# A change to a kernel

A Trainium2 kernel in raw Bass. Each change is traced through the code before it is run; then its result is given, and at the end why.

## The inputs

From the reference program:

~~~python
kernel_name = 'mk_adaln_d1_jaxref_r8_71baa8'
_drawn_inputs = setup_inputs
def setup_inputs(seed: int=0):
    np.random.seed(seed)
    _w = jnp.asarray
    def _L0_attn_setup():
        import jax, jax.numpy as jnp
        import numpy as np
        HIDDEN = 256
        KEY = 256
        EPS = 1e-05
        key = jax.random.key(seed)
        k1, k2, k3 = jax.random.split(key, 3)
        B, S = (4, 256)
        x = jax.random.normal(k1, (B, S, HIDDEN), dtype=jnp.float32)
        bq = 1.0 / np.sqrt(HIDDEN)
        qkv = jax.random.uniform(k2, (HIDDEN, KEY * 3), minval=-bq, maxval=bq, dtype=jnp.float32)
        bo = 1.0 / np.sqrt(KEY)
        o_proj = jax.random.uniform(k3, (KEY, HIDDEN), minval=-bo, maxval=bo, dtype=jnp.float32)
        gamma = jnp.ones((HIDDEN,), dtype=jnp.float32)
        beta = jnp.zeros((HIDDEN,), dtype=jnp.float32)
        return {'x': x, 'qkv': qkv, 'o_proj': o_proj, 'gamma': gamma, 'beta': beta}
    _L0_attn_in = _L0_attn_setup()
    def _L0_ffn_setup():
        import jax, jax.numpy as jnp
        import numpy as np
        TOP_K = 4
        key = jax.random.key(seed)
        ks = jax.random.split(key, 8)
        B, S, D, E, H, HS = (2, 256, 256, 16, 128, 512)
        scaled = lambda k, shape, fan: jax.random.normal(k, shape, jnp.float32) * fan ** (-0.5)
        return {'x': jax.random.normal(ks[0], (B, S, D), jnp.float32), 'w_router': scaled(ks[1], (D, E), D), 'we1': scaled(ks[2], (E, D, H), D), 'we3': scaled(ks[3], (E, D, H), D), 'we2': scaled(ks[4], (E, H, D), H), 'ws1': scaled(ks[5], (D, HS), D), 'ws3': scaled(ks[6], (D, HS), D), 'ws2': scaled(ks[7], (HS, D), HS)}
    _L0_ffn_in = _L0_ffn_setup()
    _L0_c = _w((lambda *s: np.random.randn(*s).astype(np.float32) * 0.05)(2, 256))
    _L0_wmod = _w((lambda *s: np.random.randn(*s).astype(np.float32) * 0.05)(256, 6 * 256) * 256 ** (-0.5))
    _d = {'L0_attn_x': _L0_attn_in['x'], 'L0_attn_qkv': _L0_attn_in['qkv'], 'L0_attn_o_proj': _L0_attn_in['o_proj'], 'L0_attn_gamma': _L0_attn_in['gamma'], 'L0_attn_beta': _L0_attn_in['beta'], 'L0_ffn_w_router': _L0_ffn_in['w_router'], 'L0_ffn_we1': _L0_ffn_in['we1'], 'L0_ffn_we3': _L0_ffn_in['we3'], 'L0_ffn_we2': _L0_ffn_in['we2'], 'L0_ffn_ws1': _L0_ffn_in['ws1'], 'L0_ffn_ws3': _L0_ffn_in['ws3'], 'L0_ffn_ws2': _L0_ffn_in['ws2'], 'L0_c': _L0_c, 'L0_wmod': _L0_wmod}
    _x0 = _d['L0_attn_x']
    _d['L0_attn_x'] = jax.random.normal(jax.random.fold_in(jax.random.key(seed), 1), (2, 1024, 256), dtype=_x0.dtype)
    del _x0
    return _d
def setup_inputs(seed=0):
    import zlib
    import numpy as np
    out = dict(_drawn_inputs(seed))
    spreads = {'L0_attn_gamma': (1.0, 0.6), 'L0_attn_beta': (0.0, 0.8)}
    factors = {'L0_attn_qkv': 5.127,
     'L0_attn_o_proj': 5.288,
     'L0_ffn_w_router': 3.585,
     'L0_ffn_we1': 3.366,
     'L0_ffn_we3': 3.273,
     'L0_ffn_we2': 3.227,
     'L0_ffn_ws1': 7.321,
     'L0_ffn_ws3': 6.899,
     'L0_ffn_ws2': 6.845}
    for name, (base, spread) in spreads.items():
        noise = np.random.default_rng([zlib.crc32(name.encode()), seed]).standard_normal(out[name].shape)
        drawn = base * np.exp(spread * noise) if base else spread * noise
        out[name] = jnp.asarray(drawn.astype(out[name].dtype))
    for name, factor in factors.items():
        out[name] = (out[name] * factor).astype(out[name].dtype)
    return out
~~~

## The kernel

This version passes the check below. Parts that the changes do not touch are left out, as marked.

~~~python
from contextlib import ExitStack
import concourse.bass as bass
from concourse import mybir
F32 = mybir.dt.float32
F32R = mybir.dt.float32r
I32 = mybir.dt.int32
U32 = mybir.dt.uint32
ALU = mybir.AluOpType
ACT = mybir.ActivationFunctionType
AX = mybir.AxisListType
PE_ENGINE, SP_ENGINE, DVE_ENGINE = mybir.EngineType.PE, mybir.EngineType.SP, mybir.EngineType.DVE
P = 128
D = 256
DC = D // P
B, S = 2, 1024
T = B * S
NT = S // P
TILES = B * NT
# ... lines 19 to 22 left out
SH = HS // H
EX = SH + E
TB = 512
NB = T // TB
BT = TB // P
# ... lines 28 to 39 left out
ORDER = (0, 1, 2, 3, 4, 5, 8, 6, 9, 7, 10, 11, 12, 13, 14, 15)
AT = tuple(ORDER.index(tile) for tile in range(TILES))
# ... lines 42 to 52 left out
NPAIR = NTL // 2
UNITS_SH = NB * SH
RING = 4
Y_ROWS = T * (TOPK + 1) + 2 * RING * P
LOADS = ((7, 12), (0, 4), (4, 7), (12, 16))
LOAD_OF = {e: n for n, (first, end) in enumerate(LOADS) for e in range(first, end)}
def tiles_of(n):
    return range(1 if n == NPAIR - 1 else 2)
def loads_of(n):
    return sum(len(tiles_of(m)) for m in range(n % RING, n + 1, RING))
def products(n):
    return sum(1 + len(tiles_of(m)) for m in range(n + 1))
OWN = 6
RINGED = NPAIR - OWN
def own_loads():
    return sum(len(tiles_of(n)) for n in range(RINGED, NPAIR))
OWN_BEHIND = {5 + 3 * m: RINGED + m for m in range(OWN)}
# ... lines 70 to 75 stand in the diff
def end_of_place(k, b):
    if k < TOPK - 1 or GROUP_OF[b] == NG - 1:
        return k
    return TOPK + GROUP_OF[b]
ADDED_AHEAD = {NPAIR - 3: NB - 1, NPAIR - 2: 0, NPAIR - 1: 1}
def slot_of(tile):
    if tile < NT:
        return tile
    return tile if tile < NT + BT else tile - NT - BT
UNITS_OF = [index // BT + 1 for index in (index_of(t) for t in range(TILES))]
UNITS = sum(UNITS_OF)
def units_of(t):
    first, i = sum(UNITS_OF[:t]), index_of(t)
# ... lines 89 to 92 left out
def token_runs():
    runs = []
    for t, tile in enumerate(ORDER):
# ... lines 96 to 114 left out
for _group in (g for s in range(FIRST, LAST + 2) for g in norms_of(s)):
    _count = len(set(POWERS.values())) + 1
# ... lines 117 to 120 left out
UNITS_FIRST = 12
QUERY_FIRST = {1: 3, 2: 3, 3: 1}
def adaln_block(nc, x, qkv, o_proj, gamma, beta, w_router, we1, we3, we2, ws1, ws3, ws2, c_in, wmod, out):
# ... lines 124 to 126 left out
    with ctx:
# ... lines 128 to 133 left out
        def at(name, where, shape, dt=F32):
            return nc.alloc_sbuf_tensor_at(name, list(shape), dt, offset=ORIGIN + 4 * where)
# ... lines 136 to 159 left out
        rows_c = at("rows_c", SCR + 512, [B * DC, P])
        rows_gb = at("rows_gb", SCR + 640, [2 * DC, P])
        mask_raw = at("mask_raw", SCR + 1280, [P, P])
        RP = A + 12800
        rpool = at("rpool", RP, [P, Bq + 17408 - RP], F32R)
        w_hi_r = at("w_hi_routed", Bq + 3072, [P, E, WX], F32R)
        act_g = at("act_g", Bq + 15360, [P, 2, TB])
        act_t = at("act_t", Bq + 15360, [P, TAIL, TB])
        act_kept = at("act_kept", C + 2048, [P, TB])
        gated = at("gated", Bq + 16384, [P, BT, D])
        def unit(n):
            if n < UNITS_FIRST:
                return 2 * (n % 2), act_g[:, n % 2, :]
            if n == UNITS_FIRST:
                return 0, act_kept[:]
            m = (n - UNITS_FIRST) % TAIL
            return (0, 2, 6)[m], act_t[:, m, :]
        def before_unit(n):
            if n < UNITS_FIRST:
                return n - 2
            return max(n - TAIL, UNITS_FIRST - 1)
        h2T_hi = at("h2T_hi", C, [P, NB, DC, TB], F32R)
        h2T_lo = at("h2T_lo", C + 4096, [P, NB, DC, TB], F32R)
        xT_hi = at("xT_hi", C, [P, 2, 2, DC, P], F32R)
        gT_hi = at("gT_hi", C + 1024, [P, 2, 2, P], F32R)
        r_silu = at("r_silu", C + 1536, [P, 2, 2, H])
        xT_lo = at("xT_lo", C + 4096, [P, 2, 2, DC, P], F32R)
        gT_lo = at("gT_lo", C + 5120, [P, 2, 2, P], F32R)
        r_g = at("r_g", C + 5632, [P, 2, 2, H])
        x1 = at("x1", X1, [P, TILES, D])
        hrow = at("hrow", HR, [P, TILES, ROW])
        hrow_i = hrow[:].bitcast(I32)
        empty = at("empty", HR + (TILES - 1) * ROW, [P, ROW])
        xs = at("xs", HR, [P, RING, 2, ROW])
        xs_own = [at(f"xs_own{n}", where, [P, ROW]) for n, where in enumerate(
# ... lines 195 to 198 left out
        y_in = [at(f"y_in{k}", where, [P, TILES, D]) for k, where in enumerate(
# ... lines 200 to 202 left out
        ident = sb("ident", [P, P])
# ... lines 204 to 211 left out
        earlier = sb("earlier", [P, P])
# ... lines 213 to 255 left out
        def r_part(at_, n):
            return rpool[:, at_:at_ + n]
# ... lines 258 to 272 left out
        def vq(v0, q0, t):
            at = v_at(v0, ORDER[t])
            apart = q0 + t % 2 * D - at
            return r_part(at, 2 * apart).rearrange("p (two x) -> p two x", two=2)[:, :, 0:D]
# ... lines 277 to 283 left out
        ps = ctx.enter_context(nc.psum_tensor("ps", [P, 8, BANK], F32))
# ... lines 285 to 292 left out
        def pv_side(t, at_, n):
            bank = Y1 if t == TILES - 1 else 2 * (t % 2) + 1
            return ps[:, bank, at_:at_ + n]
# ... lines 296 to 300 left out
        s_out = sem("out_stored")
# ... lines 302 to 312 left out
        tl = {n: sem("t_" + n) for n in (
            "bn1", "stat1", "u", "h", "bn2", "stat2", "xlo", "negmax", "vqlo", "ptlo", "rinv", "x1", "bn3", "stat3",
# ... lines 315 to 333 left out
        s_ab, s_y, s_silu, s_g, s_gated, s_shared = (sem(n) for n in (
# ... lines 335 to 338 left out
        s_rxT, s_rxhi, s_rxlo, s_rgu, s_rsilu, s_rg, s_rgT, s_rghi, s_rglo, s_rdown, s_ry = (sem("r_" + n) for n in (
            "xT", "xhi", "xlo", "gate_up", "silu", "g", "gT", "ghi", "glo", "down", "y"))
        s_yin = [[sem(f"y_in{k}_{b}") for b in range(NB)] for k in (1, 2, 3)]
        s_mark_const, s_marks = sem("mark_const"), sem("marks")
        s_sum, s_scaled, s_done = sem("sums"), sem("rows_scaled"), sem("tiles_done")
        x_t = x.rearrange("b (i p) d -> b i p d", p=P)
        out_t = out.rearrange("b (i p) d -> (b i) p d", p=P)
        def load_routed(eng, first, end, sem_):
            for c in range(DC):
                rows = slice(c * P, (c + 1) * P)
                for w, to in ((we1, w1_at(c)), (we3, w3_at(c))):
                    eng.dma_start(w_raw_r[:, first:end, to:to + H],
# ... lines 351 to 365 left out
        def whole(b):
            return [m[:, b * BT:(b + 1) * BT, :] for m in y_in]
        block = ctx.enter_context(nc.Block())
        @block.sync
        def _(sp):
# ... lines 371 to 398 left out
            for c in range(DC):
                rows = slice(c * P, (c + 1) * P)
# ... lines 401 to 413 left out
            for n, (first, end) in enumerate(LOADS):
# ... lines 415 to 431 left out
            def load_rows(n, of, loaded):
                for i in tiles_of(n):
                    row = sp.snap(of[i], min_val=0, max_val=XG_ROWS - P)
                    sp.dma_start(rows_of(n)[i], xg[bass.ds(row, P), :]).then_inc(loaded, 16)
            for n in range(RINGED):
# ... lines 437 to 445 left out
                if n in OWN_BEHIND:
                    m = OWN_BEHIND[n]
                    sp.load(own_place, places[0:1, 2 * m:2 * m + 2])
                    if m == RINGED:
                        sp.wait_ge(s_y, UNITS_FIRST)
                        sp.wait_ge(s_shared, UNITS_FIRST // SH)
                    load_rows(m, own_place, s_own)
            for k in range(TOPK):
                for b in (3, 0, 1, 2) if k < TOPK - 1 else range(NB):
                    if b == 3 or k == TOPK - 1:
                        for r in range(RING):
                            sp.wait_ge(s_back[r], counts[end_of_place(k, b), r])
                    first = (1 + k) * T + b * TB
                    sp.dma_start(whole(b)[k], yb[first:first + TB, :].rearrange("(p t) d -> p t d", t=BT)
                                 ).then_inc(s_yin[max(k, 1) - 1][b], 16)
            for b in range(NB - 1):
# ... lines 462 to 474 stand in the diff
            nc.gpsimd.memset(ident[:], 1.0).then_inc(s_const, 1)
            nc.gpsimd.memset(mask_raw[:], 0.0).then_inc(s_const, 1)
            nc.gpsimd.memset(minus_half[:], -0.5).then_inc(s_const, 1)
            pool.wait_ge(s_const, 3)
            pool.wait_ge(s_eps, 1)
            nc.gpsimd.affine_select(out=ident[:], in_=ident[:], compare_op=ALU.is_equal, fill=0.0, base=0,
                                    pattern=[[-1, P]], channel_multiplier=1).then_inc(s_const, 1)
            nc.gpsimd.affine_select(out=mask_raw[:], in_=mask_raw[:], compare_op=ALU.is_ge, fill=MASKED,
                                    base=0, pattern=[[-1, P]], channel_multiplier=1).then_inc(s_const, 1)
            nc.gpsimd.memset(empty[:], 0.0).then_inc(s_empty, 1)
            def router_constants():
                nc.gpsimd.memset(ones[:], 1.0).then_inc(s_ones2, 1)
                nc.gpsimd.memset(earlier[:], 1.0).then_inc(s_ones2, 1)
# ... lines 488 to 506 left out
            def inverse_std(group):
                (n, t), count = group[0], POWERS[group[0]]
                norms, j = slice(n - 1, group[-1][0]), place_of(n, t)
# ... lines 510 to 513 left out
                nc.gpsimd.tensor_tensor(v, mv[:, norms, j, 1], eps[:].broadcast_to(wide), ALU.add).then_inc(s_veps, 1)
# ... lines 515 to 518 left out
            def mean_shift(n, t):
                j = place_of(n, t)
                inverted(pool, n, t)
                nc.gpsimd.tensor_scalar(shift[:, n - 1, t % 4:t % 4 + 1], mv[:, n - 1, j, 0:1],
                                        rstd[:, n - 1, j:j + 1], -1.0, ALU.mult, ALU.mult
                                        ).then_inc(tl[f"shift{n}"], 1)
            def residual(t):
# ... lines 526 to 528 left out
                mine = x1[:, ORDER[t], :]
                nc.gpsimd.tensor_tensor(mine, h[:, t % 2, :], mod_a[:, row_of(t), 2 * D:3 * D], ALU.mult
                                        ).then_inc(tl["rmul"], 1)
                done(pool, "rmul", t)
                nc.gpsimd.tensor_tensor(mine, mine, x_in[:, t % 4, :], ALU.add
# ... lines 534 to 547 left out
            for s in range(FIRST, LAST + 2):
                if -3 < s < 0:
                    residual(s + 3)
                for m, group in enumerate(norms_of(s)):
# ... lines 552 to 581 left out
        def _(act):
# ... lines 583 to 602 left out
            nc.scalar.activation(ident_r[:], ident[:], ACT.Copy).then_inc(s_constr, 1)
# ... lines 604 to 638 left out
            def silu_step(n):
# ... lines 640 to 643 left out
                elif n != UNITS_FIRST:
                    act.wait_ge(s_y, before_unit(n) + 1)
                if n == UNITS_FIRST + 1:
                    act.wait_ge(s_shared, UNITS_FIRST // SH)
# ... lines 648 to 651 left out
            def norm2(t):
# ... lines 653 to 656 left out
                nc.scalar.activation(hrow[:, t, 0:D], x1[:, ORDER[t], :], ACT.Identity, scale=rstd[:, 2, j:j + 1],
# ... lines 658 to 682 left out
            for s in range(FIRST, LAST + 1):
# ... lines 684 to 735 left out
                if 0 <= t < TILES:
# ... lines 737 to 746 left out
                    else:
                        nc.scalar.activation(vq(V_HI, Q_HI, t), ps[:, Y1, :].rearrange("p (two x) -> p two x", two=2),
# ... lines 749 to 758 left out
                if s - 1 in RANKED_AT and s < LAST:
                    router_exp(RANKED_AT.index(s - 1))
# ... lines 761 to 772 left out
            for n in range(2, UNITS_FIRST):
# ... lines 774 to 804 left out
            silu_step(UNITS_FIRST)
# ... lines 806 to 817 left out
            for n in range(UNITS_FIRST + 1, UNITS_SH):
                silu_step(n)
        @block.vector
        def _(dve):
# ... lines 822 to 825 left out
            def modulation1(b):
                dve.wait_ge(s_mod1_mm, b + 1)
                nc.vector.tensor_copy(mod_a[:, b, 0:D], ps[:, b, 0:D]).then_inc(s_mod1, 1)
                nc.vector.tensor_scalar(mod_a[:, b, D:2 * D], ps[:, b, D:2 * D], 1.0, None, ALU.add
                                        ).then_inc(s_mod1, 1)
            gates = [0]
            def gate(dst, src, tmp):
# ... lines 833 to 835 left out
                then(nc.vector.tensor_scalar(tmp, src, 0.0, 2.0, ALU.is_ge, ALU.mult))
                if src is not dst:
                    then(nc.vector.tensor_scalar(dst, src, -1.0, GATE_FLOOR, ALU.mult, ALU.max))
# ... lines 839 to 841 left out
                else:
                    dve.wait_ge(s_gt, gates[0])
                    then(nc.vector.scalar_tensor_tensor(out=dst, in0=dst, scalar=-1.0, in1=dst, op0=ALU.mult,
# ... lines 845 to 848 left out
                return nc.vector.scalar_tensor_tensor(out=dst, in0=tmp, scalar=-1.0, in1=dst, op0=ALU.add,
                                                      op1=ALU.mult)
# ... lines 851 to 859 left out
            def wvo_gate(b):
                dve.wait_ge(s_wvo_raw, 1)
                dve.wait_ge(s_ga, b + 1)
                for c in range(DC):
                    last = nc.vector.tensor_tensor(wT_sb[:, b, c, :], wT_sb[:, 2, c, :], mod_a[:, b, 2 * D:3 * D],
                                                   ALU.mult)
# ... lines 866 to 870 left out
            def modulation2():
                dve.wait_ge(s_cols_mm, 1)
                for half in range(2):
                    for c in range(DC):
                        src = ps[:, 4, (half * DC + c) * B:(half * DC + c + 1) * B]
                        last = nc.vector.tensor_scalar(mod_cols[:, :, half, c], src, float(half), None, ALU.add)
# ... lines 877 to 894 left out
            def vq_lo(t):
# ... lines 896 to 904 left out
                nc.vector.tensor_tensor(vq(V_LO, Q_LO, t), ps[:, Y1, :].rearrange("p (two x) -> p two x", two=2),
                                        vq(V_HI, Q_HI, t).bitcast(F32), ALU.subtract).then_inc(tl["vqlo"], 1)
            def norm2_lo(t):
                b, j = divmod(ORDER[t], BT)
                done(dve, "hhi", t)
                tok = slice(j * P, (j + 1) * P)
# ... lines 911 to 929 left out
            def route_choose(g):
                mine = lg[:, g % 2]
# ... lines 932 to 934 left out
                for t in range(BT):
                    link(nc.vector.max(top8[:, t, :], mine[:, t, :]))
                settle()
                nc.vector.tensor_tensor(cw[:], mine, top8[:, :, 0:1].broadcast_to(full), ALU.subtract
                                        ).then_inc(s_shifted, 1)
                fourth = top8[:, :, TOPK - 1:TOPK].broadcast_to(full)
                link(nc.vector.tensor_tensor(above[:], mine, fourth, ALU.is_gt))
                link(nc.vector.tensor_tensor(chosen[:], mine, fourth, ALU.is_equal))
                settle()
                link(nc.vector.tensor_reduce(need[:], above[:], AX.X, ALU.add))
                link(nc.vector.tensor_tensor_scan(flat(nth), flat(reset_e), flat(chosen), 0.0, ALU.mult, ALU.add))
                settle()
                link(nc.vector.tensor_scalar(need[:], need[:], -1.0, float(TOPK), ALU.mult, ALU.add))
# ... lines 948 to 950 left out
                link(nc.vector.tensor_tensor(chosen[:], chosen[:], nth[:], ALU.mult))
                settle()
                nc.vector.tensor_tensor(chosen[:], chosen[:], above[:], ALU.add).then_inc(s_chosen, 1)
            def route_count(g):
                dve.wait_ge(s_chosen, g + 1)
                link(nc.vector.tensor_tensor_scan(flat(nth), flat(reset_e), flat(chosen), 0.0, ALU.mult, ALU.add))
                link(nc.vector.tensor_reduce(in_group[:], chosen[:].rearrange("p t e -> p e t"), AX.X, ALU.add))
                settle()
                link(nc.vector.tensor_tensor(picked[:], nth[:], chosen[:], ALU.mult))
                nc.vector.tensor_tensor(carry[:, g + 1, :], carry[:, g, :], in_group[:, :, 0], ALU.add
                                        ).then_inc(s_carry, 1)
                dve.wait_ge(s_carry, g + 1)
            def rank_read(g):
# ... lines 964 to 967 left out
                nc.vector.tensor_tensor(above[:], src.rearrange("p (t e) -> p t e", e=E),
                                        region[:].rearrange("p (t e) -> p t e", t=1).broadcast_to(full), ALU.add
                                        ).then_inc(s_rank_read, 1)
            def route_slots(g):
                tiles = slice(g * BT, (g + 1) * BT)
                def end_of(m, i):
                    return m[:, tiles, D:ROW].rearrange("p t (e two) -> p t e two", two=2)[:, :, :, i]
                link(nc.vector.scalar_tensor_tensor(
                    out=end_of(hrow_i, 0), in0=nth[:], scalar=float(T),
                    in1=tok_at[:, tiles].rearrange("p (t e) -> p t e", e=1).broadcast_to(full),
                    op0=ALU.mult, op1=ALU.add))
                dve.wait_ge(s_rexp, g + 1)
                link(nc.vector.tensor_tensor(cw[:], cw[:], chosen[:], ALU.mult))
                settle()
                link(nc.vector.tensor_reduce(total[:], cw[:], AX.X, ALU.add))
                dve.wait_ge(s_rank_read, g + 1)
                for k in range(TOPK):
                    link(nc.vector.scalar_tensor_tensor(out=matched[:, k, :], in0=flat(picked), scalar=float(k + 1),
                                                        in1=flat(above), op0=ALU.is_equal, op1=ALU.mult))
# ... lines 987 to 989 left out
                link(nc.vector.scalar_tensor_tensor(out=end_of(hrow, 1), in0=cw[:], scalar=TOPK / (TOPK + 1.0),
                                                    in1=total[:].broadcast_to(full), op0=ALU.mult, op1=ALU.mult))
                settle()
                with nc.allow_low_precision(reason="whole numbers, one of each sum is not nought"):
                    nc.vector.tensor_reduce(slot_u[:, tiles, :].rearrange("p t k -> p k t"),
                                            matched[:].rearrange("p k (t e) -> p k t e", e=E), AX.X, ALU.add
                                            ).then_inc(s_slots, 1)
            def route_places():
# ... lines 998 to 1006 left out
                link(nc.vector.tensor_reduce(tiles_of.rearrange("p (e m) -> p e m", m=1), over[:], AX.X, ALU.add))
# ... lines 1008 to 1010 left out
                link(nc.vector.tensor_tensor_scan(upto, ones[:, 0:E], tiles_of, 0.0, ALU.mult, ALU.add))
# ... lines 1012 to 1017 left out
                link(nc.vector.tensor_reduce(tv[:, 0:1], past, AX.X, ALU.add))
                settle()
                link(nc.vector.tensor_tensor(a1, own, from_, ALU.mult))
                link(nc.vector.tensor_tensor(a2, own, count, ALU.mult))
                settle()
                link(nc.vector.tensor_reduce(tv[:, 1:2], a1, AX.X, ALU.add))
                link(nc.vector.tensor_reduce(tv[:, 2:3], a2, AX.X, ALU.add))
                settle()
                link(nc.vector.tensor_scalar(tv[:, 3:4], lane[:], tv[:, 1:2], float(P), ALU.subtract, ALU.mult))
# ... lines 1027 to 1030 left out
                link(nc.vector.tensor_scalar(tv[:, 7:8], tv[:, 6:7], 2.0, float(D), ALU.mult, ALU.add))
# ... lines 1032 to 1034 left out
                link(nc.vector.scalar_tensor_tensor(out=tv[:, 5:6], in0=tv[:, 0:1], scalar=float(CAP), in1=tv[:, 4:5],
                                                    op0=ALU.mult, op1=ALU.add))
                nc.vector.tensor_tensor(tv[:, 8:9], tv[:, 3:4], tv[:, 4:5], ALU.subtract).then_inc(s_tv, 1)
            def route_marks():
# ... lines 1039 to 1045 left out
                link(nc.vector.tensor_reduce(last_tile[:, TOPK:ENDS, :], begun_of, AX.X, ALU.add))
                settle()
                link(nc.vector.tensor_scalar(last_tile[:, TOPK:ENDS, 0], last_tile[:, TOPK:ENDS, 0],
                                             tb[:, 3, E - 1:E], None, ALU.add))
                settle()
                dve.wait_ge(s_mark_const, 1 + RING)
                for first, end in ((0, TOPK), (TOPK, ENDS)):
# ... lines 1053 to 1058 left out
                    link(nc.vector.tensor_reduce(passed[:, first:end, :],
                                                 begun.rearrange("p (k r n) -> p k r n", k=n, r=RING), AX.X, ALU.add))
                    settle()
                nc.vector.scalar_tensor_tensor(out=marks[:], in0=passed[:], scalar=32.0,
                                               in1=sent_all[:].broadcast_to((P, ENDS, RING)),
                                               op0=ALU.mult, op1=ALU.min).then_inc(s_marks, 1)
            def route_tables():
# ... lines 1066 to 1075 left out
                link(nc.vector.tensor_tensor(aside[:, 0, :], aside[:, 0, :], spare[:], ALU.mult))
# ... lines 1077 to 1085 left out
            def g_step(n):
                bank, whole = unit(n)
                dve.wait_ge(s_silu, n + 1)
                nc.vector.scalar_tensor_tensor(out=whole, in0=whole, scalar=1.0 / (TOPK + 1), in1=ps[:, bank + 1, :],
                                               op0=ALU.mult, op1=ALU.mult).then_inc(s_g, 1)
            def shared_out(b):
                dve.wait_ge(s_y, SH * (b + 1))
# ... lines 1093 to 1097 left out
                for i in range(2):
                    nc.vector.tensor_tensor(gated[:, i * BT // 2:(i + 1) * BT // 2, :],
                                            ps[:, 4 + i, :].rearrange("p (t d) -> p t d", d=D), gate_, ALU.mult
                                            ).then_inc(s_gated, 1)
                dve.wait_ge(s_gated, 2 * (b + 1))
                mine = x1[:, b * BT:(b + 1) * BT, :]
                done(dve, "z2", max(AT[b * BT:(b + 1) * BT]))
                nc.vector.tensor_tensor(mine, mine, gated[:], ALU.add).then_inc(s_shared, 1)
            sums = [0]
            def then(ins):
                sums[0] += 1
                ins.then_inc(s_sum, 1)
            def summed():
                dve.wait_ge(s_sum, sums[0])
            def add_place(b, k):
                y = whole(b)
                dve.wait_ge(s_yin[k - 1][b], 32 if k == 1 else 16)
                if k > 1:
                    summed()
                then(nc.vector.tensor_tensor(y[0], y[0], y[k], ALU.add))
            def gate_of(b, n):
                return gate_b[:, b * TB // S:b * TB // S + 1, :].broadcast_to((P, n, D))
            def scale(b):
                y = whole(b)[0]
                summed()
                nc.vector.tensor_tensor(y, y, gate_of(b, BT), ALU.mult).then_inc(s_scaled, 1)
            def finish(b):
                mine = x1[:, b * BT:(b + 1) * BT, :]
# ... lines 1126 to 1141 stand in the diff
                nc.vector.tensor_tensor(x1[:, ORDER[t], :], h[:, t % 2, :], mod_a[:, row_of(t), 2 * D:3 * D], ALU.mult
                                        ).then_inc(tl["rmul"], 1)
            def residual_added(t):
                done(dve, "rmul", t)
                nc.vector.tensor_tensor(x1[:, ORDER[t], :], x1[:, ORDER[t], :], x_in[:, t % 4, :], ALU.add
                                        ).then_inc(tl["resid"], 1)
            def stats1(a):
                dve.wait_ge(s_x[a % 4], (a // 4 + 1) * 16)
                stats(1, x_in[:, a % 4, :], a)
            def norm1_centred(c):
                done(dve, "stat1", c)
                done(dve, "resid", c - 2)
                done(dve, "xn", c - 2)
                if index_of(c) == 0:
                    dve.wait_ge(s_mod1, 2 * (row_of(c) + 1))
                nc.vector.scalar_tensor_tensor(out=h[:, c % 2, :], in0=x_in[:, c % 4, :],
                                               scalar=mv[:, 0, c % 4, 0:1], in1=mod_a[:, row_of(c), D:2 * D],
                                               op0=ALU.subtract, op1=ALU.mult).then_inc(tl["u"], 1)
            def norm1_scaled(c):
                inverted(dve, 1, c)
                done(dve, "u", c)
                nc.vector.scalar_tensor_tensor(out=h[:, c % 2, :], in0=h[:, c % 2, :],
                                               scalar=rstd[:, 0, c % 4:c % 4 + 1], in1=mod_a[:, row_of(c), 0:D],
                                               op0=ALU.mult, op1=ALU.add).then_inc(tl["h"], 1)
# ... lines 1166 to 1203 left out
            for s in range(0, LAST + 1):
# ... lines 1205 to 1231 left out
                if 0 <= t < TILES:
                    done(dve, "exp", t)
                    done(dve, "x1", t - 4)
# ... lines 1235 to 1241 left out
                if 0 <= t < TILES:
                    if t in RANKED_AT:
                        rank_read(RANKED_AT.index(t))
# ... lines 1245 to 1249 left out
                    nc.vector.scalar_tensor_tensor(out=x1[:, ORDER[t], :], in0=pv_out(t),
                                                   scalar=rinv[:, t % 4:t % 4 + 1], in1=x1[:, ORDER[t], :],
                                                   op0=ALU.mult, op1=ALU.add).then_inc(tl["x1"], 1)
# ... lines 1253 to 1256 left out
                if 0 <= t < TILES:
                    done(dve, "x1", t)
                    stats(3, x1[:, ORDER[t], :], t)
# ... lines 1260 to 1275 left out
                if s in RANKED_AT:
                    route_choose(RANKED_AT.index(s))
                if s in RANKED_AT:
                    route_count(RANKED_AT.index(s))
                if s - 1 in RANKED_AT:
                    route_slots(RANKED_AT.index(s - 1))
# ... lines 1282 to 1297 left out
            for n in range(SH, UNITS_FIRST):
# ... lines 1299 to 1333 left out
            def g_rows(n):
                dve.wait_ge(s_rsilu, n + 1)
                dve.wait_ge(s_kept, kept(n))
                of = slice(2 * n, 2 * n + len(tiles_of(n)))
                nc.vector.tensor_tensor(dest[:, of], ends[:, n, 0:len(tiles_of(n)), 0].bitcast(I32),
                                        aside[:, 0, of], ALU.max).then_inc(s_rg, 1)
                for i in tiles_of(n):
                    nc.vector.scalar_tensor_tensor(out=r_g[:, n % 2, i, :], in0=r_silu[:, n % 2, i, :],
                                                   scalar=ends[:, n, i, 1:2],
                                                   in1=ps[:, n % 2, i * D + H:(i + 1) * D], op0=ALU.mult,
                                                   op1=ALU.mult).then_inc(s_rg, 1)
            g_step(UNITS_FIRST)
            x_lo_rows(0)
            shared_out(UNITS_FIRST // SH - 1)
            for n in range(NPAIR + 1):
                if n in ADDED_AHEAD:
                    add_place(ADDED_AHEAD[n], 1)
                if n < NPAIR:
                    g_rows(n)
                if n == 0:
                    x_lo_rows(1)
                if n + 2 < NPAIR:
# ... lines 1356 to 1365 stand in the diff
            finish(0)
            add_place(1, 3)
            g_step(UNITS_FIRST + 2)
            scale(1)
            finish(1)
            add_place(2, 3)
# ... lines 1372 to 1381 stand in the diff
                nc.tensor.matmul(dst, w[0], x_[0], start=first, stop=False)
                nc.tensor.matmul(dst, w[0], x_[1], start=False, stop=False)
                return nc.tensor.matmul(dst, w[1], x_[0], start=False, stop=last)
            def modulation(dst, n0, n1, b):
                for c in range(DC):
                    last = nc.tensor.matmul(dst, silu_c[:, b, c:c + 1].broadcast_to((P, P)), wmod_sb[:, c, n0:n1],
                                            start=(c == 0), stop=(c == DC - 1))
                return last
            def turning(count):
                for _ in range(count):
                    nc.tensor.matmul(ps[:, X0, 0:P], eps[:].broadcast_to((P, P)), eps[:].broadcast_to((P, P)),
                                     start=True, stop=True)
            def rows_turned(rows, at_):
                nc.tensor.transpose(ps[:, 3, D + at_:D + at_ + 4], rows[:], ident[0:4, 0:4]).then_inc(s_turned, 1)
# ... lines 1396 to 1405 left out
            for m, bank in ((0, 6), (1, 7), (2, 5)):
                for k in range(DC):
                    for c in range(DC):
                        last = nc.tensor.transpose(ps[:, bank, k * D + c * P:k * D + (c + 1) * P],
                                                   qkv_sb[:, c, m * D + k * P:m * D + (k + 1) * P], ident[:])
# ... lines 1411 to 1433 left out
            def modulation2():
                pe.wait_ge(s_ld_wmod[2], 16)
                for half in range(2):
                    for m in range(DC):
                        n0 = (3 + half) * D + m * P
                        for c in range(DC):
                            last = nc.tensor.matmul(ps[:, 4, (half * DC + m) * B:(half * DC + m + 1) * B],
# ... lines 1441 to 1445 left out
            def transpose_back(t):
# ... lines 1447 to 1451 left out
                if t < TILES:
                    for c in range(DC):
                        last = nc.tensor.transpose(ps[:, Y0, c * P:(c + 1) * P], hrow[:, t, c * P:(c + 1) * P],
                                                   ident[:])
                if t > 0:
                    for c in range(DC):
                        last = nc.tensor.transpose(ps[:, Y0, D + c * P:D + (c + 1) * P], h2f[:, (t - 1) % 2, c, :],
                                                   ident[:])
                last.then_inc(tl["h2T"], 1)
            def logits(t, to):
# ... lines 1462 to 1464 left out
                for c in range(DC):
                    last = nc.tensor.matmul(to, h2f[:, t % 2, c, :], wr[:, c, :], start=(c == 0), stop=(c == DC - 1))
                return last
            def rank(g, to):
# ... lines 1469 to 1472 left out
                by_tile = to.rearrange("p (t e) -> p t e", e=E)
                nc.tensor.matmul(to, earlier[:], chosen[:].rearrange("p t e -> p (t e)"), start=True, stop=False)
# ... lines 1475 to 1479 left out
                                 start=False, stop=True).then_inc(s_rank_mm, 1)
            def tile_places():
                pe.wait_ge(s_carry, NG)
                nc.tensor.matmul(ps[:, Y1, COUNT_AT:COUNT_AT + E], ones[:], carry[:, NG, :], start=True, stop=True)
                nc.tensor.matmul(ps[:, Y1, COUNT_AT + E:COUNT_AT + E + NG - 1], ones[:],
                                 carry[:, 1:NG, E - 1:E].rearrange("p g e -> p (g e)"), start=True, stop=True)
            def tile_values():
                pe.wait_ge(s_tv, 1)
                for n, what in enumerate((5, 7, 6, 8, 2)):
                    last = nc.tensor.matmul(ps[:, Y0, n * NTL:(n + 1) * NTL], tv[:, what:what + 1].broadcast_to((P, P)),
                                            ident[:, 0:NTL], start=True, stop=True)
                last.then_inc(s_places_mm, 1)
            def gate_up(n):
                b, e = divmod(n, SH)
                pe.wait_ge(s_wlo_s, min(e, n) + 1)
                if n >= 2:
                    pe.wait_ge(s_g, before_unit(n) + 1)
                elif n == 1:
                    done(pe, "exp", TILES - 1)
                first = unit(n)[0]
                for bank, to in ((first, w1_at), (first + 1, w3_at)):
                    if n == 0 and to is w3_at:
                        done(pe, "x1", TILES - 2)
                    for c in range(DC):
                        cols_ = slice(to(c), to(c) + H)
                        last = split3(ps[:, bank, :], (w_hi_s[:, e, cols_], w_lo_s[:, e, cols_]),
                                      (h2T_hi[:, b, c, :], h2T_lo[:, b, c, :]), c == 0, c == DC - 1)
                last.then_inc(s_ab, 1)
            def down(n, tiles=range(BT)):
                b, e = divmod(n, SH)
                pe.wait_ge(s_g, n + 1)
                for j in tiles:
                    if e == 0 and 0 < b < NB - 1 and j % 2 == 0:
                        pe.wait_ge(s_gated, 2 * (b - 1) + j // 2 + 1)
                    to = ps[:, 4 + j // 2, j % 2 * D:(j % 2 + 1) * D]
                    tok = slice(j * P, (j + 1) * P)
                    last = nc.tensor.matmul(to, unit(n)[1][:, tok], w_raw_s[:, e, W2:WX],
                                            start=(e == 0 and b < NB - 1 and j % 2 == 0), stop=(e == SH - 1),
                                            skip_group_check=True)
                if BT - 1 in tiles or n == UNITS_SH - 1:
# ... lines 1520 to 1526 stand in the diff
                    nc.tensor.matmul(ps[:, 4 + j // 2, j % 2 * D:(j % 2 + 1) * D], ident[:],
                                     y_in[k][:, (NB - 1) * BT + j, :], start=(first and j % 2 == 0), stop=False,
                                     skip_group_check=True)
            for s in range(FIRST, LAST + 1):
                if s == -1:
                    modulation1()
                    gate_a()
                if s == 0:
                    gate_b(0)
                    gate_b(1)
                t = s - 1
                if 0 <= t < TILES:
                    if t == 0:
                        pe.wait_ge(s_cols, 1)
                    if t == 1:
                        pe.wait_ge(s_gb_raw, 1)
                    done(pe, "exp", t)
                    for u, first, n in units_of(t):
                        done(pe, "ptlo", u - 2)
                        for j in range(n):
                            last = nc.tensor.transpose(ps[:, X0 + u % 2, j * P:(j + 1) * P],
                                                       probs[:, t % 2, (first + j) * P:(first + j + 1) * P], ident[:])
                        last.then_inc(tl["pT"], 1)
                t = s
                if 0 <= t < TILES:
# ... lines 1552 to 1562 left out
                    for first in range(0, i + 1, BT):
# ... lines 1564 to 1566 left out
                        if first > 0:
                            done(pe, "x1", t - 2)
                        four, keys = slot_of(row0 + first) // BT, slice(0, (end - first) * P)
# ... lines 1570 to 1578 left out
                if 0 <= t < TILES:
# ... lines 1580 to 1585 left out
                    for c in range(DC):
                        last = nc.tensor.transpose(ps[:, Y0, c * P:(c + 1) * P], xn[:, t % 2, c * P:(c + 1) * P],
                                                   ident[:])
# ... lines 1589 to 1592 left out
                if 0 <= t < TILES:
                    done(pe, "xf", t)
                    done(pe, "vqlo", t - 1)
                    mine = [keys_of(m, t) for m in (xnT_hi, xnT_lo)]
                    def values(bank):
                        done(pe, "xlo", t)
                        if index_of(t) == 0:
                            pe.wait_ge(s_wvo_lo, row_of(t) + 1)
                        for c in range(DC):
                            last = split3(ps[:, bank, 0:D], [m[:, c, :] for m in mine],
                                          (wvo_hi[:, row_of(t), c, :], wvo_lo[:, row_of(t), c, :]), c == 0, c == DC - 1)
                        return last
# ... lines 1605 to 1611 left out
                    if t in QUERY_FIRST:
# ... lines 1613 to 1615 left out
                        done(pe, "x1", t - 3)
                        values(QUERY_FIRST[t]).then_inc(tl["vq"], 1)
                    else:
                        queries()
                        values(Y1).then_inc(tl["vq"], 1)
# ... lines 1621 to 1624 left out
                if 0 <= t < TILES:
                    done(pe, "x1", t - 2)
# ... lines 1627 to 1630 left out
                    if t in RANKED_AT:
                        rank(RANKED_AT.index(t), pv_side(t, RANK_AT, BT * E))
# ... lines 1633 to 1649 left out
            def last_logits(t):
                done(pe, "x1", TILES - 1)
# ... lines 1652 to 1656 left out
            def load_experts(first, end, to):
                pe.load(expert[2 * to:2 * (to + end - first)], places[0:1, 2 * NTL + 2 * first:2 * NTL + 2 * end])
            transpose_back(TILES - 2)
            down(0)
            last_logits(TILES - 3)
            for n in range(2, UNITS_FIRST):
                gate_up(n)
                if n == 2:
                    last_logits(TILES - 2)
                    transpose_back(TILES - 1)
                    down(1)
# ... lines 1668 to 1677 left out
                if n == UNITS_FIRST - HELD // 8:
                    pe.wait_ge(s_places, 3)
                if n >= UNITS_FIRST - HELD // 8:
                    first = 8 * (n - UNITS_FIRST) + HELD
                    load_experts(first, first + 8, first)
                if n >= 4:
                    down(n - 2)
            down(UNITS_FIRST - 2)
            gate_up(UNITS_FIRST)
# ... lines 1687 to 1690 left out
            def rows_back(n):
# ... lines 1692 to 1694 left out
                for i in tiles_of(n):
                    for c in range(DC):
                        last = nc.tensor.transpose(ps[:, 6 + n % 2, (i * DC + c) * P:(i * DC + c + 1) * P],
                                                   rows_of(n)[i][:, c * P:(c + 1) * P], ident[:])
                last.then_inc(s_rxT, 1)
            def rows_gate_up(n, of):
                pe.wait_ge(s_rxlo, n + 1)
                if n < 2:
                    pe.wait_ge(s_g, UNITS_FIRST + 1)
# ... lines 1704 to 1706 left out
                for i in tiles_of(n):
                    for c in range(DC):
                        last = split3(ps[:, n % 2, i * D:(i + 1) * D],
                                      (xT_hi[:, n % 2, i, c, :], xT_lo[:, n % 2, i, c, :]),
                                      (row(w_hi_r, of[i], c * D, (c + 1) * D), row(w_lo_r, of[i], c * D, (c + 1) * D)),
                                      c == 0, c == DC - 1)
                last.then_inc(s_rgu, 1)
            def g_back(n):
                pe.wait_ge(s_rg, products(n))
                if n < 2:
                    pe.wait_ge(s_g, UNITS_FIRST)
                for i in tiles_of(n):
                    last = nc.tensor.transpose(ps[:, 2 + n % 2, i * P:(i + 1) * P], r_g[:, n % 2, i, :], ident[:])
                last.then_inc(s_rgT, 1)
            def rows_down(n, of):
# ... lines 1722 to 1724 left out
                else:
                    pe.wait_ge(s_gated, 2 * (UNITS_FIRST // SH))
                for i in tiles_of(n):
                    last = split3(ps[:, 4 + n % 2, i * D:(i + 1) * D], (gT_hi[:, n % 2, i, :], gT_lo[:, n % 2, i, :]),
                                  (row(w_hi_r, of[i], W2, WX), row(w_lo_r, of[i], W2, WX)), True, True)
                last.then_inc(s_rdown, 1)
            down(UNITS_FIRST - 1, range(0, BT // 2))
            rows_back(0)
            down(UNITS_FIRST - 1, range(BT // 2, BT))
            rows_back(1)
            of = {}
            for n in range(NPAIR + 2):
                done_pairs = n - 2
                if done_pairs > 0 and done_pairs % 8 == 0 and HELD + done_pairs <= NPAIR:
                    load_experts(HELD + done_pairs - 8, HELD + done_pairs, done_pairs - 8)
                if n < NPAIR:
                    of[n] = experts_of(n)
                    rows_gate_up(n, of[n])
                if n + 2 < NPAIR:
                    rows_back(n + 2)
                if 0 <= n - 1 < NPAIR:
                    g_back(n - 1)
                if 0 <= n - 2:
                    rows_down(n - 2, of[n - 2])
# ... lines 1749 to 1763 stand in the diff
def kernel(**inputs):
    import numpy as _np
    import concourse.bacc as _bacc
    from concourse import mybir as _mybir
    from concourse.bass_utils import run_bass_kernel_spmd as _run
    nc = _bacc.Bacc("TRN2", target_bir_lowering=False, num_devices=1)
    arrays, args = {}, []
    for name in _INS:
        a = _np.ascontiguousarray(inputs[name])
        arrays[f"in_{name}_dram"] = a
        args.append(nc.dram_tensor(f"in_{name}_dram", a.shape, _mybir.dt.from_np(a.dtype), kind="ExternalInput").ap())
    for i, (shape, dtype) in enumerate(_OUTS):
        dt = _mybir.dt.from_np(_np.dtype(dtype))
# ... lines 1777 to 1780 left out
~~~

## The check

Each version is built for the chip and then run in the instruction-level simulator with its race detector on. The run must end, and the outputs must be finite and agree with the reference within bounds. A version can fail by a data race, a semaphore race, a deadlock, NaN or inf, wrong values, a read of memory that it has not written, or a refusal by the build. The simulator fills memory that was never written with NaN and refuses most reads of bytes that still belong to an earlier tile.

## Change 1, to the kernel above

~~~diff
--- before.py
+++ after.py
@@ -70,6 +70,7 @@
 def kept(n):
     return sum(len(tiles_of(m)) for m in range(n + 1))
 TAIL = 3
+LAST_PIECES = (range(0, 2), range(2, 3), range(3, 4))
 NG = TILES // BT
 GROUP_OF = [max(AT[b * BT:(b + 1) * BT]) // BT for b in range(NB)]
 ENDS = TOPK + NG - 1
@@ -462,13 +463,13 @@
                 sp.wait_ge(s_done, b + 1)
                 for t in range(b * BT, (b + 1) * BT):
                     sp.dma_start(out_t[t], x1[:, t, :]).then_inc(s_out, 16)
-            for i in range(2):
-                sp.wait_ge(s_done, NB + i)
-                two = slice((2 * NB - 2 + i) * BT // 2, (2 * NB - 1 + i) * BT // 2)
-                sp.dma_start(out_t[two].rearrange("t p d -> p t d"), x1[:, two, :]).then_inc(s_out, 16)
+            for n, piece in enumerate(LAST_PIECES):
+                sp.wait_ge(s_done, NB + n)
+                of = slice((NB - 1) * BT + piece[0], (NB - 1) * BT + piece[-1] + 1)
+                sp.dma_start(out_t[of].rearrange("t p d -> p t d"), x1[:, of, :]).then_inc(s_out, 16)
             for r in range(RING):
                 sp.wait_ge(s_back[r], 16 * loads_of(NPAIR - RING + r))
-            sp.wait_ge(s_out, 16 * (TILES - 2))
+            sp.wait_ge(s_out, 16 * (TILES - BT + len(LAST_PIECES)))
         @block.gpsimd
         def _(pool):
             nc.gpsimd.memset(eps[:], EPS).then_inc(s_eps, 1)
@@ -1126,16 +1127,20 @@
                 dve.wait_ge(s_shared, b + 1)
                 dve.wait_ge(s_scaled, b + 1)
                 nc.vector.tensor_tensor(mine, mine, whole(b)[0], ALU.add).then_inc(s_done, 1)
-            def last_shared(i):
-                dve.wait_ge(s_y, UNITS_SH - 1 + 2 * i)
-                nc.vector.tensor_tensor(gated[:, (1 - i) * BT // 2:(2 - i) * BT // 2, :],
-                                        ps[:, 4 + i, :].rearrange("p (t d) -> p t d", d=D), gate_of(NB - 1, BT // 2),
-                                        ALU.mult).then_inc(s_gated, 1)
-            def last_rows(i):
-                j = 2 * NB - 2 + i
-                mine = x1[:, j * BT // 2:(j + 1) * BT // 2, :]
-                dve.wait_ge(s_gated, 2 * (NB - 1) + i + 1)
-                nc.vector.tensor_tensor(mine, mine, gated[:, (1 - i) * BT // 2:(2 - i) * BT // 2, :], ALU.add
+            def last_shared(n, piece):
+                first, m = piece[0], len(piece)
+                to = (first + BT // 2) % BT
+                dve.wait_ge(s_y, UNITS_SH - 1 + n + (BT - 1 in piece))
+                at_ = first % 2 * D
+                nc.vector.tensor_tensor(gated[:, to:to + m, :],
+                                        ps[:, 4 + first // 2, at_:at_ + m * D].rearrange("p (t d) -> p t d", d=D),
+                                        gate_of(NB - 1, m), ALU.mult).then_inc(s_gated, 1)
+            def last_rows(n, piece):
+                first = (NB - 1) * BT + piece[0]
+                to = (piece[0] + BT // 2) % BT
+                mine = x1[:, first:first + len(piece), :]
+                dve.wait_ge(s_gated, 2 * (NB - 1) + n + 1)
+                nc.vector.tensor_tensor(mine, mine, gated[:, to:to + len(piece), :], ALU.add
                                         ).then_inc(s_done, 1)
             def residual_scaled(t):
                 done(dve, "resid", t - 1)
@@ -1356,10 +1361,11 @@
                     x_lo_rows(n + 2)
                 if 0 <= n - 1:
                     g_rows_lo(n - 1)
+            add_place(NB - 1, 2)
             add_place(2, 1)
             add_place(0, 2)
+            add_place(1, 2)
             g_step(UNITS_FIRST + 1)
-            add_place(1, 2)
             add_place(2, 2)
             add_place(0, 3)
             scale(0)
@@ -1372,10 +1378,9 @@
             g_step(UNITS_FIRST + 3)
             scale(2)
             finish(2)
-            last_shared(0)
-            last_rows(0)
-            last_shared(1)
-            last_rows(1)
+            for n, piece in enumerate(LAST_PIECES):
+                last_shared(n, piece)
+                last_rows(n, piece)
         @block.tensor
         def _(pe):
             def split3(dst, w, x_, first, last):
@@ -1520,7 +1525,7 @@
                     last.then_inc(s_y, 1)
             def place_sum(k, first):
                 if k == 0:
-                    pe.wait_ge(s_sum, list(ADDED_AHEAD.values()).index(NB - 1) + 1)
+                    pe.wait_ge(s_sum, len(ADDED_AHEAD) + 1)
                 else:
                     pe.wait_ge(s_yin[k - 1][NB - 1], 16)
                 for j in range(BT):
@@ -1749,15 +1754,14 @@
             gate_up(UNITS_FIRST + 1)
             pe.wait_ge(s_ry, NPAIR)
             place_sum(0, True)
-            place_sum(2, False)
             down(UNITS_FIRST)
             gate_up(UNITS_FIRST + 2)
             down(UNITS_FIRST + 1)
             gate_up(UNITS_FIRST + 3)
             place_sum(3, False)
-            for half in (range(0, BT // 2), range(BT // 2, BT)):
-                down(UNITS_FIRST + 2, half)
-                down(UNITS_FIRST + 3, half)
+            for piece in LAST_PIECES:
+                down(UNITS_FIRST + 2, piece)
+                down(UNITS_FIRST + 3, piece)
 _INS = ['L0_attn_x', 'L0_attn_qkv', 'L0_attn_o_proj', 'L0_attn_gamma', 'L0_attn_beta', 'L0_ffn_w_router',
         'L0_ffn_we1', 'L0_ffn_we3', 'L0_ffn_we2', 'L0_ffn_ws1', 'L0_ffn_ws3', 'L0_ffn_ws2', 'L0_c', 'L0_wmod']
 _OUTS = [((B, S, D), 'float32')]
~~~

### Trace

1. Hunks in order.
 - `LAST_PIECES`: three tile ranges, 0-1, 2 and 3, of the last token block.
 - SP: three output stores instead of two, on `s_done` and `s_out`.
 - `last_shared` and `last_rows`: per piece; they touch `gated`, PSUM banks 4 and 5, `s_y`, `s_gated`, `s_done`.
 - DVE order: `add_place(NB - 1, 2)` is new and `add_place(1, 2)` moves before `g_step(UNITS_FIRST + 1)`; `y_in`, `s_sum`, `s_yin`.
 - DVE tail: a loop over pieces.
 - `place_sum`: the `s_sum` threshold changes.
 - PE tail: `place_sum(2, False)` is removed and the last downs go by piece.

2. Constants. T = 2048, TB = 512, so NB = 4 and BT = 4. HS is drawn as 512 and H as 128, so SH = 4 and `UNITS_SH` = 16. TILES = 16.

3. Output stores. Do the counts agree? `finish(0..2)` brings `s_done` to 3. `last_rows` n brings it to 4, 5 and 6, and SP waits `NB + n` = 4, 5, 6. The slices are 12:14, 14:15 and 15:16, matching `mine`. The end wait is 16 * (16 - 4 + 3) = 240, against 12 single stores plus 3 piece stores, 15 * 16 = 240. The counts agree.

4. `place_sum(0, True)` now waits `s_sum` >= 4. Which increments come first? `ADDED_AHEAD` issues `add_place(3,1)`, `add_place(0,1)` and `add_place(1,1)`, giving 1, 2, 3. The next is `add_place(NB - 1, 2)`, which calls `summed()` (wait 3) and increments to 4. All come from one DVE queue, strict FIFO by the Trainium skill's tensor engine page, so the fourth increment is the block 3 sum. `y_in[0]` block 3 then holds places 0, 1 and 2.

5. Is place 2 still covered once `place_sum(2, False)` goes? Its wait was `s_yin[1][3]` >= 16. `add_place(3, 2)` waits `s_yin[k - 1][b]`, which is `s_yin[1][3]` with 16. SP loads `whole(3)[2]` into that semaphore (`max(2,1) - 1` = 1). Place 3 still enters through `place_sum(3, False)`. The sum has each place once.

6. Could the new wait deadlock? PE stands at `s_sum` >= 4 before `down(UNITS_FIRST)`. DVE reaches the fourth sum after its pair loop, ahead of `g_step(UNITS_FIRST + 1)`. The loads of place 2 depend on `s_back` of the row products. PE has already waited `s_ry` at `NPAIR`, so those products have left PSUM. DVE waits nothing that PE issues later. The SP counts are computed in left-out lines, but nothing printed closes a cycle.

7. The moved `add_place(1, 2)`: it waits `s_yin[1][1]` and `summed()`. PE's `down(UNITS_FIRST + 1)` needs `s_g` >= 14 from the later `g_step`, but `gate_up(14)` needs only max(11, 11) + 1 = 12. No loop forms. `scale(0)` still calls `summed()` after all the adds of block 0.

8. `s_y` counts. The increment sits under `if BT - 1 in tiles or n == UNITS_SH - 1`. Downs 0 to 13 give 14. Then:
 - `down(14, 0:2)` none, `down(15, 0:2)` 15.
 - `down(14, 2:3)` none, `down(15, 2:3)` 16.
 - `down(14, 3:4)` 17, `down(15, 3:4)` 18.
 The waits are 15 + n + (3 in piece): 15, 16, 18. Each piece waits for exactly its own end.

9. `gated` against `act_t`. `act_t` starts at Bq + 15360 and its third part covers Bq + 16384 to 16896, the first two tiles of `gated`. Unit 14 has m = 2, so it lives there. Piece 0 has `to` = 2, words 16896 to 17408, clear of it. Piece 1 has `to` = 0, words 16384 to 16640, which are unit 14's tokens 0 to 255, tiles 0 and 1. Those were read by `down(14, 0:2)`, before `s_y` reached 15. Tile 3's tokens lie at 16768 to 16896, inside `gated[1]`, which only piece 2 writes, after 18. No byte is overwritten early.

10. `s_gated`: three `shared_out` calls give 6; the new waits are 7, 8 and 9. The PSUM slice for tile 3 is bank 5 from 256, width 256, and `gate_of(3, m)` matches the shape. The DVE multiply has one PSUM tensor input and an SBUF gate, which is legal.

11. Banks of the pieces. Piece 0 goes to `4 + j // 2` = 4, in both columns. Piece 1 goes to bank 5, columns 0:256. Piece 2 goes to bank 5, columns 256:512. The former halves were exactly bank 4 and bank 5. Does anything keep DVE's read of piece 1 apart from PE's writes of piece 2?
 - DVE: `dve.wait_ge(s_y, ...)` with 16, then it reads `ps[:, 5, 0:256]` on 128 partitions.
 - PE: after the matmul that raises `s_y` to 16, it goes to `down(14, range(3, 4))`. Its waits are `pe.wait_ge(s_g, n + 1)` = 15, then 16 for unit 15, both already met for the earlier pieces. The `s_gated` wait in `down` needs `e == 0`; here e is 2 and 3. So PE writes `ps[:, 5, 256:512]` with no wait on `s_gated` 8.
 Increment 16 orders tile 2's writes before the read; nothing orders the read against tile 3's matmuls.

12. Do disjoint columns excuse it? The Trainium skill's PSUM page says a TensorE write and a VectorE read in one bank and quadrant at one time collide, disjoint columns included, with wrong read data; a guard must go by bank. Both accesses cover all four quadrants, so no quadrant separates them.

13. Could timing hide it? DVE must first do `last_shared(0)` and `last_rows(0)`, while PE has only a few 256-column matmuls left, so PE may often be finished. That is duration, not an ordering. The `16` threshold permits the overlap, whereas piece 0 (bank 4 read, bank 5 written) and piece 2 (after 18) are apart.

14. Weighing. Counts, stores, sums, `gated` reuse and progress all close. The one open place is bank 5: DVE's read in `last_shared(1, range(2, 3))` against PE's `down(14)` and `down(15)` on tile 3. A detector that judges PSUM by bank should refuse it; a pass remains possible if it judges only bytes or actual overlap in time. The forecast is a race through a PSUM bank conflict.

Verdict before the run: it fails with a data race (chance of passing: 20 in 100).

### Result

The version failed with a data race.

~~~text
PsumBankConflict: PSUM bank conflict (core 0): DVE READ(ps) and the earlier PE WRITE(ps) both use PSUM bank 5, partitions 0-31, and nothing orders them: the earlier instruction is PE instruction #2023 and engine DVE is only synchronized with PE instructions through #2021.
Prior Instruction I-9923 :  PE Matmult wait:S[g]>=16 out=[dt.float32@ps_set+2816:[[4096, 128], [1, 256]]] in=[dt.float32@w_raw_shared_49_set+2816:[[3072, 128], [1, 256]], dt.float32@act_t_71_set+384:[[1536, 128], [1, 128]]] start_tensor_calc=False stop_tensor_calc=True tile_size=(128, 128) tile_position=(0, 0)  update:S[down_mm]++1
Current Instruction I-5224 : DVE TensorTensor wait:S[down_mm]>=16 out=[dt.float32@gated_73_set:[[1024, 128], [1, 256]]] in=[dt.float32@ps_set+2560:[[4096, 128], [1, 256]], dt.float32@gate_b_104_set+256:[[512, 128], [1, 256]]] op=AluOpType.mult  update:S[shared_gated]++1
~~~

## Trying a fix

Step 11 found this fault: DVE I-5224, the `last_shared` read of bank 5 after `s_y` 16, against PE I-9923, tile 3's matmul (#2023; DVE knows #2021). PE must wait for that read, `s_gated` 8, before piece 2, which keeps all three pieces.

~~~diff
--- before.py
+++ after.py
@@ -1760,5 +1760,7 @@
             gate_up(UNITS_FIRST + 3)
             place_sum(3, False)
-            for piece in LAST_PIECES:
+            for n, piece in enumerate(LAST_PIECES):
+                if piece[0] % 2:
+                    pe.wait_ge(s_gated, 2 * (NB - 1) + n)
                 down(UNITS_FIRST + 2, piece)
                 down(UNITS_FIRST + 3, piece)
~~~

Only the piece that starts at tile 3 waits, for `s_gated` 2 * 3 + 2 = 8, raised when DVE completes its read of tile 2. That read needs only `s_y` 16, already issued by PE, so no cycle closes. Increment 9 needs `s_y` 18 and follows the new wait. Piece 0 reads bank 4, which PE no longer writes. The remaining risk is a fault in the moved sums that the conflict hid. Chance of passing: 90 in 100.

The patched version passed the check.

The run confirms that `s_gated` 8 before tile 3's downs closes the conflict, and that no further fault shows in this check; the patched version was not run on a chip. It cures the fault and keeps three pieces, but gives up the overlap of those downs with DVE's read of tile 2. "needs only `s_y` 16" omits that DVE's queue first passes `last_rows(0)`, on `s_gated` 7. Piece 1 could instead wait `s_y` 18, which would hold its read until tile 3's downs are done; that was not run.

## Why change 1 failed

The Trainium skill's PSUM page gives the rule: guard by bank and quadrant, disjoint columns included. Before the change each half was a whole bank, 4 then 5, so the increment that DVE waited on came after the last matmul into the bank it read. A chip is harmed if the two overlap in time. DVE does two operations of piece 0 first, so PE has likely finished; not run.

The trace in hindsight. The forecast was right. Steps 11 and 12 decided it, and they hold. The result settles step 14's doubt: the checker judges the bank and the ordering, not bytes alone. Step 6 rested partly on left-out SP counts; the patched version ran to its end, so no deadlock was hidden there. The trace named no second fault, and the run of the patched version showed none.

To carry over. When a drain of PSUM is cut into smaller pieces, check that each piece's bank gets no further matmul in the quadrants being read after the increment its reader waits on, unless that matmul waits for the read; disjoint columns of one bank do not separate TensorE from VectorE.
